# A change to a kernel

A Trainium2 kernel in raw Bass. Each change is traced through the code before it is run; then its result is given, and at the end why.

## The inputs

From the reference program:

~~~python
kernel_name = 'mk_gps_d1_gnn_r16_95bb1b'
~~~

The reference program's inputs, by name, type and shape:

~~~text
x: float32 [3125, 256]
src: int32 [100000]
dst: int32 [100000]
edge_attr_16: float32 [100000, 16]
L0_gnn_W_l: float32 [256, 256]
L0_gnn_b_l: float32 [256]
L0_gnn_W_r: float32 [256, 256]
L0_gnn_b_r: float32 [256]
L0_gnn_W_e: float32 [256, 16]
L0_gnn_att: float32 [4, 64]
L0_gnn_bias: float32 [256]
L0_mix_Wq: float32 [4, 256, 256]
L0_mix_Wk: float32 [4, 256, 256]
L0_mix_Wv: float32 [4, 256, 256]
L0_mix_Wo: float32 [4, 256, 256]
L0_mix_bo: float32 [4, 256]
L0_mix_ln1_g: float32 [4, 256]
L0_mix_ln1_b: float32 [4, 256]
L0_mix_W1: float32 [4, 256, 1024]
L0_mix_b1: float32 [4, 1024]
L0_mix_W2: float32 [4, 1024, 256]
L0_mix_b2: float32 [4, 256]
L0_mix_ln2_g: float32 [4, 256]
L0_mix_ln2_b: float32 [4, 256]
L0_ffn_Wr: float32 [256, 8]
L0_ffn_W1s: float32 [256, 1024]
L0_ffn_b1s: float32 [1024]
L0_ffn_W2s: float32 [1024, 256]
L0_ffn_b2s: float32 [256]
L0_ffn_W1p: float32 [8, 256, 1024]
L0_ffn_b1p: float32 [8, 1024]
L0_ffn_W2p: float32 [8, 1024, 256]
L0_ffn_b2p: float32 [8, 256]
~~~

## The kernel

This version passes the check below. Parts that the changes do not touch are left out, as marked.

~~~python
from contextlib import ExitStack
import numpy as np
import concourse.bass as bass
from concourse import mybir
F32 = mybir.dt.float32
I32 = mybir.dt.int32
U32 = mybir.dt.uint32
ALU = mybir.AluOpType
ACT = mybir.ActivationFunctionType
AX = mybir.AxisListType
N, D = 3125, 256
P = 125
NT = N // P
GT = 5
NG = NT // GT
GN = GT * P
KC = D // 128
# ... lines 18 to 22 left out
NTE = -(-E // TE)
# ... lines 24 to 26 left out
GH = 4
HD = D // GH
GW = HD + 2
GD = GH * GW
IG = 4
BSTEPS = 7
# ... lines 33 to 46 left out
WEIGH, SUM, ADD = 10, 11, 12
AHEAD = 3
SLOPE = 0.2
LOW = -float(2 ** 100)
MH, MD = 8, 32
FF = 1024
FC = FF // 128
QK_SCALE = float(MD) ** -0.25
EPS = 1e-5
LOWEST = -3.0e38
CONSTS = 2
class Names:
    def __init__(self, nc):
        self._nc, self._all = nc, {}
    def __getitem__(self, name):
        if name not in self._all:
            self._all[name] = self._nc.alloc_semaphore(name=name)
# ... lines 64 to 72 left out
def layer_norm(v, s, tag, n, src, dst, st, mv, ve, rstd):
    v.sem_inc(s[tag + "_seen"], 1)
    for j in range(GT):
        v.bn_stats(st[:, j, :], src(j)).then_inc(s[tag + "_stats"], 1)
    v.wait_ge(s[tag + "_stats"], GT * n + GT)
    v.sem_inc(s[tag + "_seen"], 1)
    for j in range(GT):
        v.bn_aggr(mv[:, j, :], st[:, j, :]).then_inc(s[tag + "_aggr"], 1)
    v.wait_ge(s[tag + "_aggr"], GT * n + GT)
    v.tensor_scalar(ve[:, :], mv[:, :, 1], EPS, None, ALU.add).then_inc(s[tag + "_vareps"], 1)
    v.wait_ge(s[tag + "_rstd"], n + 1)
    for j in range(GT):
        v.tensor_scalar(dst(j), src(j), mv[:, j, 0:1], rstd[:, j:j + 1],
                        ALU.subtract, ALU.mult).then_inc(s[tag + "_out"], 1)
def rstd_side(p, s, tag, n, ve, rstd, mhalf):
    p.wait_ge(s[tag + "_vareps"], n + 1)
    p.tensor_tensor(rstd[:, :], ve[:, :], mhalf[:, :], ALU.pow).then_inc(s[tag + "_rstd"], 1)
def all_stats(v, s, tag, src, st, mv, ve, ready=None):
    for t in range(NT):
        if ready and t % GT == 0:
            ready(t // GT)
        v.bn_stats(st[:, t, :], src(t)).then_inc(s[tag + "_stats"], 1)
    v.wait_ge(s[tag + "_stats"], NT)
    for t in range(NT):
        v.bn_aggr(mv[:, t, :], st[:, t, :]).then_inc(s[tag + "_aggr"], 1)
    v.wait_ge(s[tag + "_aggr"], NT)
    v.tensor_scalar(ve[:, :], mv[:, :, 1], EPS, None, ALU.add).then_inc(s[tag + "_vareps"], 1)
    v.wait_ge(s[tag + "_rstd"], 1)
def normalised(v, s, tag, g, src, dst, mv, rstd):
    for t in range(g * GT, (g + 1) * GT):
        v.tensor_scalar(dst(t), src(t), mv[:, t, 0:1], rstd[:, t:t + 1], ALU.subtract, ALU.mult).then_inc(s[tag + "_out"], 1)
def row(x, g, j):
    return x[:, g * GT + j, :] if isinstance(g, int) else x[:, bass.ds(g * GT + j, 1), :].rearrange("p a d -> p (a d)")
def picked(a, l):
    if isinstance(l, int):
        return a[l]
    return a[bass.ds(l, 1)].rearrange("a b c -> (a b) c" if len(a.shape) == 3 else "a b -> (a b)")
def mixer(nc, s, XS, ident, w, xg_d, x, xn_d, sums_d, xx_d):
    with ExitStack() as c:
        def sb(name, shape, dt=F32):
            return c.enter_context(nc.sbuf_tensor(name, shape, dt))
# ... lines 114 to 126 stand in the diff
        w2 = sb("m_w2", [128, FC, D])
        ln1 = sb("m_ln1", [128, 2, KC])
        ln2 = sb("m_ln2", [128, 2, KC])
        b1 = sb("m_b1", [128, FC])
        bias = sb("m_bias", [P, 2, D])
        ones = sb("m_ones", [128, 128])
        st = sb("m_st", [P, GT, 6])
        mv = sb("m_mv", [P, GT, 2])
# ... lines 135 to 154 stand in the diff
        pH = ps("m_pH", [128, 4, 512])
        pO0 = ps("m_pO0", [128, 512])
# ... lines 157 to 170 stand in the diff
            def load_attn(l):
                for i, name in enumerate(("Wq", "Wk", "Wv")):
                    sp.dma_start(wqkv[:, :, i * D:(i + 1) * D], chunked(picked(w[name], l))).then_inc(s["m_attn_w"], 16)
                sp.dma_start(wo[:, :, :], chunked(picked(w["Wo"], l))).then_inc(s["m_attn_w"], 16)
                sp.dma_start(ln1[:, 0, :], picked(w["ln1_g"], l)).then_inc(s["m_attn_w"], 16)
                sp.dma_start(ln1[:, 1, :], picked(w["ln1_b"], l)).then_inc(s["m_attn_w"], 16)
# ... lines 177 to 186 left out
            with sp.Fori(0, DEPTH - 1) as l:
                sp.wait_ge(s["m_o_out"], PER_O * l + OUT_ATTN(NG - 2) + GT + 2)
                load_attn(l + 1)
                sp.wait_ge(s["m_o_out"], PER_O * l + PER_O + 2)
                load_ff(l + 1)
        @block.gpsimd
        def _(p):
            p.memset(mhalf[:, :], -0.5).then_inc(s["m_const"], 1)
            p.memset(ones[:, :], 1.0).then_inc(s["m_const"], 1)
# ... lines 196 to 202 stand in the diff
            def parts_of(g):
                rows = slice(g * GN, (g + 1) * GN) if isinstance(g, int) else bass.ds(g * GN, GN)
                for n, a in enumerate((x, xn_d, sums_d)):
                    p.dma_start(parts[:, n, :, :], a[rows, :].rearrange("(t p) d -> p t d", p=P)).then_inc(s["m_parts"], 16)
            def summed(g, n):
                p.wait_ge(s["m_parts"], 48 * n + 48)
                p.sem_inc(s["m_seen"], 1)
                p.tensor_tensor(parts[:, 0, :, :], parts[:, 0, :, :], parts[:, 1, :, :], ALU.add).then_inc(s["m_sum"], 1)
                p.wait_ge(s["m_sum"], 2 * n + 1)
                p.tensor_tensor(parts[:, 0, :, :], parts[:, 0, :, :], parts[:, 2, :, :], ALU.add).then_inc(s["m_sum"], 1)
                p.wait_ge(s["m_sum"], 2 * n + 2)
# ... lines 214 to 233 stand in the diff
        @block.tensor
        def _(pe):
            def cols(g, j):
                return slice((g * GT + j) * P, (g * GT + j + 1) * P) if isinstance(g, int) else bass.ds((g * GT + j) * P, P)
            def transposes(n, src, ready, count, outs):
                pe.wait_ge(s[ready], count)
                pe.wait_ge(s["m_t_out"], n + 1)
                pe.wait_ge(s["m_o_out"], outs + 2)
                for k in range(KC):
# ... lines 243 to 273 stand in the diff
                    o = pO[(j + parity) % 2][0:P, :]
                    if (j + parity) % 2:
                        pe.wait_ge(s["m_t_out"], t_out + 1)
                    pe.wait_ge(s["m_o_out"], PER_O * l + base + j + 1)
# ... lines 278 to 280 left out
            def attn_out(l, g, base, parity):
                t_out = PER_T * l + FILL_Q[4] + 1 if g < 2 else T2(l, g - 1) + 1
                out_rows(l, base, parity, lambda k, j: HT[:, k, cols(g, j)], MO, KC, t_out)
            def mlp_out(l, g, base, parity):
                pe.wait_ge(s["m_gelu"], FC * (NG * l + g) + FC + 2)
                out_rows(l, base, parity, lambda k, j: HID[:, k, j * P:(j + 1) * P], w2, FC,
                         T2(l, min(g + 1, NG - 1)) + 1)
            def hidden(l, g):
                pe.wait_ge(s["m_t_out"], T2(l, g) + 2)
                for f in range(FC):
                    b = 2 * (f % 2)
                    pe.wait_ge(s["m_gelu"], FC * (NG * l + g) + f + 1)
                    for h, (at, n) in enumerate(HALVES):
                        for k in range(KC):
                            ins = pe.matmul(pH[:, b + h, 0:n], w1[:, k, f * 128:(f + 1) * 128], H2[:, k, at:at + n],
                                            start=(k == 0), stop=(k == KC - 1))
                    ins.then_inc(s["m_hid"], 1)
            pe.wait_ge(s["m_const"], 3)
# ... lines 299 to 331 stand in the diff
                for m in range(KC):
                    pe.wait_ge(s["m_o_out"], PER_O * l + m + 1)
                    pe.matmul(pO[m], CT[:, m, :], wo[:, m, :], start=True, stop=True).then_inc(s["m_o_full"], 1)
# ... lines 335 to 365 stand in the diff
                    for f in range(FC):
                        b = 2 * (f % 2)
                        a.wait_ge(s["m_hid"], FC * (NG * l + g) + f + 1)
                        for h, (at, n) in enumerate(HALVES):
                            ins = a.activation(HID[:, f, at:at + n], pH[:, b + h, 0:n], ACT.Gelu, bias=b1[:, f:f + 1])
                        ins.then_inc(s["m_gelu"], 1)
        @block.vector
        def _(v):
            def norm(n, src, dst):
                layer_norm(v, s, "m_ln", n, src, dst, st, mv, ve, rstd)
            def out_transposed(n, dst, ln=None):
                v.wait_ge(s["m_t_full"], n + 1)
                for k in range(KC):
                    o = dst(k).rearrange("p (j q) -> p j q", j=GT)
                    i = pT[:, GT * k:GT * k + GT, 0:P]
                    if ln is None:
                        ins = v.tensor_copy(o, i)
                    else:
                        ins = v.tensor_scalar(o, i, ln[:, 0, k:k + 1], ln[:, 1, k:k + 1], ALU.mult, ALU.add)
# ... lines 385 to 417 stand in the diff
                v.wait_ge(s["m_biased"], 2 * NG * l + n + 1)
                v.sem_inc(s["m_bias_seen"], 1)
                for j in range(GT):
                    v.wait_ge(s["m_o_full"], PER_O * l + base + j + 1)
                    x = row(XS, g, j)
                    v.tensor_tensor(x, x, pO[(j + parity) % 2][0:P, :], ALU.add).then_inc(s["m_o_out"], 1)
# ... lines 424 to 479 stand in the diff
                    v.tensor_scalar(MO[:, m, :], pO[m], rk[:, m:m + 1], None, ALU.mult).then_inc(s["m_o_out"], 1)
# ... lines 481 to 496 stand in the diff
                with v.Fori(1, NG - 1) as g:
# ... lines 498 to 504 stand in the diff
    with ExitStack() as keep:
        def kept(name, shape, dt=F32):
            return keep.enter_context(nc.sbuf_tensor(name, shape, dt))
# ... lines 508 to 512 left out
        with ExitStack() as c:
# ... lines 514 to 520 left out
            st = c.enter_context(nc.sbuf_tensor("p_st", [P, NT, 6], F32))
            mv = c.enter_context(nc.sbuf_tensor("p_mv", [P, NT, 2], F32))
            ve = c.enter_context(nc.sbuf_tensor("p_ve", [P, NT], F32))
            rstd = c.enter_context(nc.sbuf_tensor("p_rstd", [P, NT], F32))
            mhalf = c.enter_context(nc.sbuf_tensor("p_mhalf", [P, NT], F32))
            pT = c.enter_context(nc.psum_tensor("p_pT", [128, 12, 128], F32))
            pP = c.enter_context(nc.psum_tensor("p_pP", [128, 2, 2, 512], F32))
            def sb(name, shape, dt=F32):
                return c.enter_context(nc.sbuf_tensor(name, shape, dt))
# ... lines 530 to 568 left out
            def _(sp):
                sp.dma_start(ends_i[:, 0, :], g["dstT"][0:1, 0:NTE].broadcast_to([NW, NTE])).then_inc(s["i_ends"], 16)
                sp.dma_start(ends_i[:, 1, :], g["dstT"][TE - 1:TE, 0:NTE].broadcast_to([NW, NTE])).then_inc(s["i_ends"], 16)
                for q in range(2):
                    sp.dma_start(XS[:, q * GT:(q + 1) * GT, :], x[q * GN:(q + 1) * GN, :].rearrange("(t p) d -> p t d", p=P)).then_inc(s[f"p_x{q}"], 16)
# ... lines 574 to 591 left out
                sp.dma_start(xn_d.rearrange("(t p) d -> p t d", p=P), XS[:, :, :]).then_inc(s["p_stored"], 16)
# ... lines 593 to 620 left out
            def _(a):
                for q in range(2, NG):
                    a.dma_start(XS[:, q * GT:(q + 1) * GT, :], x[q * GN:(q + 1) * GN, :].rearrange("(t p) d -> p t d", p=P)).then_inc(s[f"p_x{q}"], 16)
# ... lines 624 to 631 left out
            def _(p):
                p.memset(mhalf[:, :], -0.5).then_inc(s["p_const"], 1)
# ... lines 634 to 645 left out
                for k in range(CH):
                    at = bass.IndirectOffsetOnAxis(ap=tile_i[:, k:k + 1], axis=0)
                    p.indirect_dma_start(out=dst_i[:, k, :], out_offset=None, in_=g["dst"], in_offset=at).then_inc(s["i_dst"], 16)
                    p.indirect_dma_start(out=src_i[:, k, :], out_offset=None, in_=g["src"], in_offset=at).then_inc(s["i_src"], 16)
                    if k == 4:
                        rstd_side(p, s, "p_ln", 0, ve, rstd, mhalf)
                for k in range(CH):
                    at = bass.IndirectOffsetOnAxis(ap=tile_i[:, k:k + 1], axis=0)
# ... lines 654 to 658 left out
            def _(pe):
# ... lines 660 to 662 left out
                pe.matmul(pN[:, NW:2 * NW], wide[:, 0, :], ident[0:NW, 0:NW], start=True, stop=True)
                pe.matmul(pN[:, 2 * NW:3 * NW], wide[:, 1, :], ident[0:NW, 0:NW], start=True, stop=True).then_inc(s["i_tab"], 1)
                for q in range(NG):
# ... lines 666 to 668 left out
                    for k in range(KC):
                        for j in range(GT):
                            ins = pe.transpose(pT[:, GT * k + j, 0:P], XS[:, GT * q + j, k * 128:(k + 1) * 128], ident[0:P, 0:P])
# ... lines 672 to 675 left out
                for w in range(NW):
# ... lines 677 to 684 left out
                    if 0 <= n < 2 * CH:
# ... lines 686 to 689 left out
                        pe.transpose(pX[n % 2], t[:, n % CH, :], ident[:, :]).then_inc(s["i_x"], 1)
                pe.wait_ge(s["i_any"], 2)
                pe.transpose(pN[0:2 * CH, 0:128], anyb[:, :, :].rearrange("p n c -> p (n c)"), ident[:, :]).then_inc(s["i_any_turned"], 1)
            @block.vector
            def _(v):
# ... lines 695 to 705 left out
                then(v.tensor_reduce(counts[:, :], below[:, :, :], AX.X, ALU.add))
# ... lines 707 to 709 left out
                v.tensor_scalar(wide[:, 0, :], one28[:, :], nitems[:, 0:1], None, ALU.mult).then_inc(s["i_wide"], 1)
                v.tensor_scalar(wide[:, 1, :], one28[:, :], counts[:, 1:2], None, ALU.mult).then_inc(s["i_wide"], 1)
# ... lines 712 to 733 left out
                for t in range(NT):
                    if t % GT == 0:
                        v.wait_ge(s[f"p_x{t // GT}"], 16)
                    v.bn_stats(st[:, t, :], XS[:, t, :]).then_inc(s["p_ln_stats"], 1)
                v.wait_ge(s["p_ln_stats"], NT)
                for t in range(NT):
                    v.bn_aggr(mv[:, t, :], st[:, t, :]).then_inc(s["p_ln_aggr"], 1)
                v.wait_ge(s["p_ln_aggr"], NT)
                v.tensor_scalar(ve[:, :], mv[:, :, 1], EPS, None, ALU.add).then_inc(s["p_ln_vareps"], 1)
# ... lines 743 to 763 left out
                v.tensor_tensor(dl[:, :, :], dst_f[:, :, :], base[:, :].unsqueeze(2).broadcast_to([128, CH, TE]), ALU.subtract).then_inc(s["i_dl"], 1)
                v.wait_ge(s["p_linear"], 1)
                half = by_head(attx[:, :])
                beside = (ok[:, 1, :, :], dst_f[:, :, :])
                def between(w):
# ... lines 769 to 775 left out
                    elif w == 3:
                        v.wait_ge(s["i_inside"], 2)
                        v.tensor_tensor(ok[:, 0, :, :], ok[:, 0, :, :], ok[:, 1, :, :], ALU.mult).then_inc(s["i_inside"], 1)
                    elif w == 4:
                        v.wait_ge(s["i_inside"], 3)
                        v.wait_ge(s["i_next"], 1)
                        v.tensor_tensor(ok[:, 0, :, :], ok[:, 0, :, :], dst_f[:, :, :], ALU.mult).then_inc(s["i_key"], 1)
# ... lines 783 to 799 left out
                    elif FLAGS + 2 <= w < FLAGS + 4:
                        n = w - FLAGS - 2
                        v.wait_ge(s["i_unlike"], n + 1)
                        v.tensor_scalar(beside[n], beside[n], LOW, None, ALU.mult).then_inc(s["i_breaks"], 1)
# ... lines 804 to 819 left out
        with ExitStack() as mid:
            ACC = mid.enter_context(nc.sbuf_tensor("g_acc", [WN, NW, MW], F32))
            with ExitStack() as c:
                def sb(name, shape, dt=F32):
                    return c.enter_context(nc.sbuf_tensor(name, shape, dt))
# ... lines 825 to 842 left out
                OH = sb("b_oh", [TE, 2, IG, WN])
# ... lines 844 to 946 left out
                def _(pe):
                    def slot(i, base, t):
# ... lines 949 to 1009 left out
                        elif tau == 4:
                            pe.wait_ge(s["c_fade"], n)
                            row = OH[0:1, (t - SUM) % 2, 0, :]
# ... lines 1013 to 1018 left out
                def _(a):
                    def slot(i, base, t):
# ... lines 1021 to 1030 left out
                        if exists(base, t, -WEIGH):
                            ts = (t - WEIGH) % RING
                            of, m = PCX[:, ts // BSTEPS, :, :, :], M[:, t % 2, :, :]
                            first = IG * (ts % BSTEPS)
# ... lines 1035 to 1150 left out
            with ExitStack() as c:
                def sb(name, shape, dt=F32):
                    return c.enter_context(nc.sbuf_tensor(name, shape, dt))
# ... lines 1154 to 1159 left out
                S = sb("e_s", [WN, NW, D])
# ... lines 1161 to 1232 left out
                def _(v):
# ... lines 1234 to 1273 left out
                    for n in range(2):
                        at = slice(n * HALF, (n + 1) * HALF)
                        half = S[:, at, :]
                        hd = half.rearrange("p w (h d) -> p w h d", h=GH)
                        summed = ACC[:, at, 0:GD].rearrange("p w (h d) -> p w h d", h=GH)[:, :, :, 0:HD]
# ... lines 1279 to 1285 left out
BS = 256
# ... lines 1287 to 1290 left out
def experts(nc, s, XS, ident, w, out, xg_d, y_d, xx_d):
    with ExitStack() as c:
        def sb(name, shape, dt=F32):
            return c.enter_context(nc.sbuf_tensor(name, shape, dt))
        def ps(name, shape):
            return c.enter_context(nc.psum_tensor(name, shape, F32))
        HT = sb("f_ht", [128, KC, N])
# ... lines 1298 to 1303 left out
        HID = sb("f_hid", [128, 2, FC, BS])
# ... lines 1305 to 1310 left out
        ones = sb("f_ones", [P, P])
        st = sb("f_st", [P, NT, 6])
        mv = sb("f_mv", [P, NT, 2])
        ve = sb("f_ve", [P, NT])
        rstd = sb("f_rstd", [P, NT])
        mhalf = sb("f_mhalf", [P, NT])
# ... lines 1317 to 1335 left out
        before = sb("f_before", [P, BLOCKS, EXPERTS])
# ... lines 1337 to 1341 left out
        pH = ps("f_pH", [128, 4, 512])
# ... lines 1343 to 1359 left out
        def _(sp):
# ... lines 1361 to 1373 left out
            for g in range(NG):
                tiles, nodes = slice(g * GT, (g + 1) * GT), slice(g * GN, (g + 1) * GN)
# ... lines 1376 to 1554 left out
        def _(v):
# ... lines 1556 to 1563 left out
            def whole(g):
                tiles = XS[:, g * GT:(g + 1) * GT, :]
# ... lines 1566 to 1682 left out
def gps_layer(nc, a, out):
    with ExitStack() as c:
        zone = c.enter_context(nc.sbuf_tensor("XS", [128, NT * D], F32))
        XS = zone[0:P, :].rearrange("p (t d) -> p t d", d=D)
        ident = c.enter_context(nc.sbuf_tensor("ident", [128, 128], F32))
# ... lines 1688 to 1712 left out
def laid_out(inputs):
    a = {n: np.asarray(v) for n, v in inputs.items()}
    tiles = NTE + 1
# ... lines 1716 to 1745 left out
~~~

## The check

Each version is built for the chip and then run in the instruction-level simulator with its race detector on. The run must end, and the outputs must be finite and agree with the reference within bounds. A version can fail by a data race, a semaphore race, a deadlock, NaN or inf, wrong values, a read of memory that it has not written, or a refusal by the build. The simulator fills memory that was never written with NaN and refuses most reads of bytes that still belong to an earlier tile.

## Change 1, to the kernel above

~~~diff
--- before.py
+++ after.py
@@ -114,13 +114,13 @@
         def ps(name, shape):
             return c.enter_context(nc.psum_tensor(name, shape, F32))
         KK = sb("m_kk", [P, NT, D])
-        VV = sb("m_vv", [P, NT, D])
+        KE = sb("m_ke", [P, NT, D])
         HT = sb("m_ht", [128, KC, N])
         H2 = sb("m_h2", [128, KC, GN])
         N2 = sb("m_n2", [P, GT, D])
         HID = sb("m_hid", [128, FC, GN])
         QE = sb("m_qe", [P, 2, GT, D])
-        QN = sb("m_qn", [P, GT, D])
+        QH = HID[0:P, :, :].rearrange("p f n -> p (f n)")[:, 0:3 * GT * D].rearrange("p (g j d) -> p g j d", g=3, d=D)
         wqkv = sb("m_wqkv", [128, KC, 3 * D])
         wo = sb("m_wo", [128, KC, D])
         w1 = sb("m_w1", [128, KC, FF])
@@ -135,20 +135,23 @@
         ve = sb("m_ve", [P, GT])
         rstd = sb("m_rstd", [P, GT])
         mhalf = sb("m_mhalf", [P, NT])
-        st0 = sb("m_st0", [P, NT, 6])
-        mv0 = sb("m_mv0", [P, NT, 2])
-        ve0 = sb("m_ve0", [P, NT])
-        rstd0 = sb("m_rstd0", [P, NT])
+        st0 = sb("m_st0", [P, NG - 1, GT, 6])
+        mv0 = sb("m_mv0", [P, NG - 1, GT, 2])
+        ve0 = sb("m_ve0", [P, NG - 1, GT])
+        rstd0 = sb("m_rstd0", [P, NG - 1, GT])
         zero = sb("m_zero", [128, D])
         parts = sb("m_parts", [P, 3, GT, D])
-        qmax = sb("m_qmax", [P, GT, MH])
+        qmax = sb("m_qmax", [P, GT * MH])
         qsum = sb("m_qsum", [P, GT * MH])
-        qrec = sb("m_qrec", [P, GT * MH])
+        qrec = sb("m_qrec", [P, NG, GT * MH])
         KM = sb("m_kmax", [P, D])
-        KG = sb("m_kgroup", [P, D])
+        KG = sb("m_kgroup", [P, 2, D])
         KS = sb("m_ksum", [P, GT, D])
+        KX = KS
         kcol = sb("m_kcol", [128, KC])
         kdiag = sb("m_kdiag", [128, KC, 128])
+        KH = sb("m_kh", [128, KC, D])
+        KB = sb("m_kb", [128, KC, D])
         CT = sb("m_ct", [128, KC, 128])
         rk = sb("m_rk", [128, KC])
         MO = sb("m_mo", [128, KC, D])
@@ -157,14 +160,21 @@
         pT = ps("m_pT", [128, 12, 128])
         pO = (pO0[:, 0:D], pT[:, 10:12, :].rearrange("p a b -> p (a b)"))
         block = c.enter_context(nc.Block())
+        def queries(g):
+            return QE[:, g, :, :] if g < 2 else QH[:, g - 2, :, :]
+        def by_heads(a):
+            return a.rearrange("p j (h d) -> p (j h) d", h=MH)
         PER_T, PER_O = 15, 52
-        FILL_Q = (4, 6, 7, 8, 9)
-        FILL_LN1 = (0, 1, 2, 3, 5)
+        FILL_LN1 = (0, 1, 2, 3, 4)
+        FILL_Q = (5, 6, 7, 8, 9)
+        LN1_DONE = (5, 15, 25, 35, 40)
+        TILES = 2 * NT
+        ROWS_OF = lambda u: (u + 2) % 4
         T2 = lambda l, g: PER_T * l + 10 + g
         OUT_FIRST, OUT_LAST = 2, 47
         OUT_ATTN = lambda g: 7 + 10 * g
         OUT_MLP = lambda g: 12 + 10 * g
-        KM_STEPS = NG + 1
+        KX_STEPS = NG + 2
         ATTN_DMAS, FF_DMAS = 7, 6
         @block.sync
         def _(sp):
@@ -196,7 +206,8 @@
             p.memset(CT[:, :, :], 0.0).then_inc(s["m_const"], 1)
             p.memset(zero[:, :], 0.0).then_inc(s["m_zero"], 1)
             p.wait_ge(s["m_const"], 3)
-            rstd_side(p, s, "m_ln0", 0, ve0, rstd0, mhalf)
+            for g in range(NG - 1):
+                rstd_side(p, s, "m_ln0", g, ve0[:, g, :], rstd0[:, g, :], mhalf[:, 0:GT])
             p.wait_ge(s["m_zero"], 1)
             p.dma_start(xg_d.rearrange("(c p) d -> p c d", p=128),
                         zero[:, :].unsqueeze(1).broadcast_to([128, xg_d.shape[0] // 128, D])).then_inc(s["m_zeroed"], 16)
@@ -214,20 +225,33 @@
                 p.sem_inc(s["m_seen"], 1)
                 rows = slice(g * GN, (g + 1) * GN) if isinstance(g, int) else bass.ds(g * GN, GN)
                 p.dma_start(xx_d[rows, :].rearrange("(t p) d -> p t d", p=P), parts[:, 0, :, :]).then_inc(s["m_xx"], 16)
-            parts_of(NG - 1)
-            summed(NG - 1, 0)
-            p.wait_ge(s["m_xx"], 16)
+            parts_of(0)
+            summed(0, 0)
             with p.Fori(0, DEPTH) as l:
+                rstd_side(p, s, "m_ln", 2 * NG * l, ve, rstd, mhalf[:, 0:GT])
                 p.wait_ge(s["m_xx"], 16 * l + 16)
                 p.sem_inc(s["m_seen"], 1)
-                parts_of(l)
-                summed(l, l + 1)
-                for g in range(1, NG):
+                parts_of(l + 1)
+                def q_norm(g):
+                    p.wait_ge(s["m_qrec"], NG * l + g + 1)
+                    q = by_heads(queries(g))
+                    p.tensor_tensor(q, q, qrec[:, g, :].unsqueeze(2).broadcast_to([P, GT * MH, MD]), ALU.mult).then_inc(s["m_qn"], 1)
+                def k_sum(g):
                     p.wait_ge(s["m_kexp"], NG * l + g + 1)
                     if g > 1:
                         p.wait_ge(s["m_ks"], (NG - 1) * l + g - 1)
-                    p.tensor_tensor(KS[:, :, :], KK[:, 0:GT, :] if g == 1 else KS[:, :, :], KK[:, g * GT:(g + 1) * GT, :], ALU.add).then_inc(s["m_ks"], 1)
-                with p.Fori(0, 2 * NG) as n:
+                    p.tensor_tensor(KS[:, :, :], KE[:, 0:GT, :] if g == 1 else KS[:, :, :], KE[:, g * GT:(g + 1) * GT, :], ALU.add).then_inc(s["m_ks"], 1)
+                q_norm(0)
+                k_sum(1)
+                q_norm(1)
+                k_sum(2)
+                summed(l + 1, l + 1)
+                q_norm(2)
+                k_sum(3)
+                q_norm(3)
+                k_sum(4)
+                q_norm(4)
+                with p.Fori(1, 2 * NG) as n:
                     rstd_side(p, s, "m_ln", 2 * NG * l + n, ve, rstd, mhalf[:, 0:GT])
             p.wait_ge(s["m_xx"], 16 * NG)
             p.wait_ge(s["m_zeroed"], 16)
@@ -243,31 +267,38 @@
                     for j in range(GT):
                         ins = pe.transpose(pT[:, GT * k + j, 0:P], src(j)[:, k * 128:(k + 1) * 128], ident[0:P, 0:P])
                 ins.then_inc(s["m_t_full"], 1)
-            def qkv(l, g, tiles):
+            def projected(l, n, g, tiles):
                 for j in tiles:
-                    t = NT * l + g * GT + j
-                    b = 2 * ((g * GT + j) % 2)
-                    pe.wait_ge(s["m_qkv_act"], t + (g == 0 and j == 0))
-                    pe.wait_ge(s["m_qkv_dve"], t + (g == 0 and j == 0))
+                    u = NT * n + g * GT + j
+                    if u >= 4:
+                        pe.wait_ge(s["m_kq_act"], TILES * l + u - 3)
                     for k in range(KC):
-                        pe.matmul(pH[0:P, b, 0:256], HT[:, k, cols(g, j)], wqkv[:, k, 0:256], start=(k == 0), stop=(k == KC - 1))
-                    for k in range(KC):
-                        ins = pe.matmul(pH[0:P, b + 1, 0:512], HT[:, k, cols(g, j)], wqkv[:, k, 256:768],
+                        ins = pe.matmul(pH[0:P, ROWS_OF(u), 0:D], HT[:, k, cols(g, j)], wqkv[:, k, (1 - n) * D:(2 - n) * D],
                                         start=(k == 0), stop=(k == KC - 1))
-                    ins.then_inc(s["m_qkv_full"], 1)
+                    ins.then_inc(s["m_kq_full"], 1)
             def context(l, g, first, last):
                 pe.wait_ge(s["m_kexp"], NG * l + g + 1)
                 for j in range(GT):
                     f, e = first and j == 0, last and j == GT - 1
-                    k_, v_ = row(KK, g, j), row(VV, g, j)
+                    n_, k_ = row(KK, g, j), row(KE, g, j)
+                    for m in range(KC):
+                        ins = pe.matmul(pH[:, m, 0:D], n_[:, m * 128:(m + 1) * 128], k_, start=f, stop=e)
+                if last:
+                    ins.then_inc(s["m_moment"], 1)
+                    pe.wait_ge(s["m_kq_act"], TILES * l + TILES)
+                    pe.wait_ge(s["m_ks"], (NG - 1) * l + NG - 1)
+                    for j in range(GT):
+                        ins = pe.matmul(pH[:, 2, 0:D], ones[0:P, :], KS[:, j, :], start=(j == 0), stop=(j == GT - 1))
+                    ins.then_inc(s["m_ksums"], 1)
+                    for m in range(KC):
+                        for j in range(GT):
+                            pe.matmul(pO0[:, m:m + 1], KS[:, j, m * 128:(m + 1) * 128], ones[0:P, 0:1], start=(j == 0), stop=(j == GT - 1))
+                    pe.wait_ge(s["m_kh"], KC * l + KC)
                     for m in range(KC):
                         half = slice(m * 128, (m + 1) * 128)
-                        pe.matmul(pH[:, m, 0:128], v_[:, half], k_[:, half], start=f, stop=e)
-                if last:
-                    pe.wait_ge(s["m_ks"], (NG - 1) * l + NG - 1)
-                    for m in range(KC):
-                        for j in range(GT):
-                            ins = pe.matmul(pH[:, 2 + m, 0:1], KS[:, j, m * 128:(m + 1) * 128], ones[0:P, 0:1], start=(j == 0), stop=(j == GT - 1))
+                        for k in range(KC):
+                            ins = pe.matmul(pH[:, 3, half], wqkv[:, k, 512 + m * 128:512 + (m + 1) * 128], KH[:, k, half],
+                                            start=(k == 0), stop=(k == KC - 1))
                     ins.then_inc(s["m_ctx"], 1)
             def out_rows(l, base, parity, lhs, rhs, chunks, t_out):
                 for j in range(GT):
@@ -299,33 +330,53 @@
             with pe.Fori(0, DEPTH) as l:
                 pe.wait_ge(s["m_attn_w"], 16 * ATTN_DMAS * l + 16 * ATTN_DMAS)
                 def ln1_turned(g):
-                    transposes(PER_T * l + FILL_LN1[g], lambda j: row(KK, g, j), "m_ln_out", 50 * l + 25, PER_O * l)
+                    transposes(PER_T * l + FILL_LN1[g], lambda j: row(KK, g, j), "m_ln_out", 50 * l + LN1_DONE[g], PER_O * l)
                 def q_turned(g):
-                    transposes(PER_T * l + FILL_Q[g], lambda j: QN[:, j, :], "m_qn", NG * l + g + 1, PER_O * l)
+                    transposes(PER_T * l + FILL_Q[g], lambda j: queries(g)[:, j, :], "m_qn", NG * l + g + 1, PER_O * l)
+                def k_max_turned():
+                    pe.wait_ge(s["m_kmax"], l + 1)
+                    for k in range(KC):
+                        ins = pe.transpose(pO0[:, k * 128:k * 128 + P], KM[:, k * 128:(k + 1) * 128], ident[0:P, 0:P])
+                    ins.then_inc(s["m_kturned"], 1)
+                def k_max_rows():
+                    pe.wait_ge(s["m_kdiag"], KC * l + KC)
+                    for k in range(KC):
+                        ins = pe.matmul(pO0[0:P, 256 + k * 128:256 + (k + 1) * 128], ones[:, 0:P], kdiag[:, k, :], start=True, stop=True)
+                    ins.then_inc(s["m_kmax_rows"], 1)
                 ln1_turned(0)
                 ln1_turned(1)
-                for g in range(NG):
-                    qkv(l, g, (0, 1))
-                    if g + 2 < NG:
-                        ln1_turned(g + 2)
-                    qkv(l, g, (2, 3))
-                    if g:
-                        q_turned(g - 1)
-                    qkv(l, g, (4,))
-                pe.wait_ge(s["m_kmax"], KM_STEPS * l + NG + 1)
-                for k in range(KC):
-                    ins = pe.transpose(pO0[:, k * 128:k * 128 + P], KM[:, k * 128:(k + 1) * 128], ident[0:P, 0:P])
-                ins.then_inc(s["m_kturned"], 1)
-                pe.wait_ge(s["m_kdiag"], KC * l + KC)
-                for k in range(KC):
-                    ins = pe.matmul(pO0[0:P, 256 + k * 128:256 + (k + 1) * 128], ones[:, 0:P], kdiag[:, k, :], start=True, stop=True)
-                ins.then_inc(s["m_kmax_rows"], 1)
-                pe.wait_ge(s["m_qkv_act"], NT * l + NT + 1)
-                pe.wait_ge(s["m_qkv_dve"], NT * l + NT + 1)
-                for g in range(NG):
-                    if g == NG - 1:
-                        q_turned(4)
-                    context(l, g, g == 0, g == NG - 1)
+                projected(l, 0, 0, (0, 1))
+                ln1_turned(2)
+                projected(l, 0, 0, (2, 3, 4))
+                projected(l, 0, 1, (0, 1))
+                ln1_turned(3)
+                projected(l, 0, 1, (2, 3, 4))
+                projected(l, 0, 2, (0, 1))
+                ln1_turned(4)
+                projected(l, 0, 2, (2, 3, 4))
+                projected(l, 0, 3, range(GT))
+                projected(l, 0, 4, range(GT))
+                projected(l, 1, 0, (0, 1, 2, 3))
+                k_max_turned()
+                projected(l, 1, 0, (4,))
+                projected(l, 1, 1, (0,))
+                k_max_rows()
+                projected(l, 1, 1, (1, 2, 3, 4))
+                projected(l, 1, 2, range(GT))
+                projected(l, 1, 3, (0, 1, 2))
+                q_turned(0)
+                projected(l, 1, 3, (3, 4))
+                projected(l, 1, 4, range(GT))
+                q_turned(1)
+                pe.wait_ge(s["m_kq_act"], TILES * l + TILES - 2)
+                context(l, 0, True, False)
+                context(l, 1, False, False)
+                q_turned(2)
+                context(l, 2, False, False)
+                context(l, 3, False, False)
+                q_turned(3)
+                context(l, 4, False, True)
+                q_turned(4)
                 pe.wait_ge(s["m_ct"], 8 * l + 8)
                 pe.wait_ge(s["m_t_out"], PER_T * l + FILL_Q[4] + 2)
                 pe.wait_ge(s["m_ksub"], NG * l + NG)
@@ -335,31 +386,54 @@
                 pe.wait_ge(s["m_o_out"], PER_O * l + 4)
                 attn_out(l, 0, OUT_FIRST, 0)
                 attn_out(l, 1, OUT_ATTN(0), 1)
-                transposes(T2(l, 0), lambda j: N2[:, j, :], "m_ln_out", 50 * l + 30, PER_O * l + OUT_ATTN(0) + GT)
+                transposes(T2(l, 0), lambda j: N2[:, j, :], "m_ln_out", 50 * l + 45, PER_O * l + OUT_ATTN(0) + GT)
                 pe.wait_ge(s["m_ff_w"], 16 * FF_DMAS * l + 16 * FF_DMAS)
                 for g in range(NG - 1):
                     if g:
                         attn_out(l, g + 1, OUT_ATTN(g), 1)
                     hidden(l, g)
-                    transposes(T2(l, g + 1), lambda j: N2[:, j, :], "m_ln_out", 50 * l + 10 * g + 35, PER_O * l + OUT_ATTN(g) + GT)
+                    transposes(T2(l, g + 1), lambda j: N2[:, j, :], "m_ln_out", 50 * l + 10 * g + 50, PER_O * l + OUT_ATTN(g) + GT)
                     mlp_out(l, g, OUT_MLP(g), 0)
                 hidden(l, NG - 1)
                 mlp_out(l, NG - 1, OUT_LAST, 1)
         @block.scalar
         def _(a):
             with a.Fori(0, DEPTH) as l:
+                def rows_out(n, g, tiles):
+                    for j in tiles:
+                        u = NT * n + g * GT + j
+                        a.wait_ge(s["m_kq_full"], TILES * l + u + 1)
+                        a.activation(queries(g)[:, j, :] if n else row(KE, g, j), pH[0:P, ROWS_OF(u), 0:D], ACT.Copy).then_inc(s["m_kq_act"], 1)
+                def q_exp(g):
+                    a.wait_ge(s["m_qless"], NG * l + g + 1)
+                    a.activation(queries(g), queries(g), ACT.Exp, scale=QK_SCALE).then_inc(s["m_qexp"], 1)
+                def k_exp(g):
+                    a.wait_ge(s["m_ksub"], NG * l + g + 1)
+                    kg = KE[:, g * GT:(g + 1) * GT, :]
+                    a.activation(kg, kg, ACT.Exp, scale=QK_SCALE).then_inc(s["m_kexp"], 1)
                 for g in range(NG):
-                    for j in range(GT):
-                        b = 2 * ((g * GT + j) % 2)
-                        a.wait_ge(s["m_qkv_full"], NT * l + g * GT + j + 1)
-                        a.activation(row(KK, g, j), pH[0:P, b + 1, 0:256], ACT.Copy)
-                        a.activation(row(VV, g, j), pH[0:P, b + 1, 256:512], ACT.Copy).then_inc(s["m_qkv_act"], 1)
-                    a.wait_ge(s["m_qkv_dve"], NT * l + g * GT + GT + 1)
-                    a.activation(QE[:, g % 2, :, :], QE[:, g % 2, :, :], ACT.Exp, scale=QK_SCALE).then_inc(s["m_qexp"], 1)
-                with a.Fori(0, NG) as g:
-                    a.wait_ge(s["m_ksub"], NG * l + g + 1)
-                    kg = KK[:, bass.ds(g * GT, GT), :]
-                    a.activation(kg, kg, ACT.Exp, scale=QK_SCALE).then_inc(s["m_kexp"], 1)
+                    rows_out(0, g, range(GT))
+                rows_out(1, 0, range(GT))
+                rows_out(1, 1, (0, 1, 2, 3))
+                q_exp(0)
+                rows_out(1, 1, (4,))
+                k_exp(0)
+                rows_out(1, 2, (0, 1))
+                k_exp(1)
+                rows_out(1, 2, (2, 3))
+                q_exp(1)
+                rows_out(1, 2, (4,))
+                rows_out(1, 3, (0, 1, 2))
+                k_exp(2)
+                rows_out(1, 3, (3,))
+                q_exp(2)
+                rows_out(1, 3, (4,))
+                rows_out(1, 4, (0, 1, 2))
+                k_exp(3)
+                rows_out(1, 4, (3, 4))
+                q_exp(3)
+                k_exp(4)
+                q_exp(4)
                 a.wait_ge(s["m_ff_w"], 16 * FF_DMAS * l + 16 * FF_DMAS)
                 with a.Fori(0, NG) as g:
                     a.wait_ge(s["m_o_full"], PER_O * l + 10 * g + 7)
@@ -385,33 +459,37 @@
                 ins.then_inc(s["m_t_out"], 1)
             def group_cols(g):
                 return lambda k: HT[:, k, g * GN:(g + 1) * GN] if isinstance(g, int) else HT[:, k, bass.ds(g * GN, GN)]
-            def q_tile(l, g, j):
-                t = NT * l + g * GT + j
-                b = 2 * ((g * GT + j) % 2)
-                v.wait_ge(s["m_qkv_full"], t + 1)
-                q = pH[0:P, b, 0:256].rearrange("p (h d) -> p h d", h=MH)
-                v.tensor_reduce(qmax[:, j, :], q, AX.X, ALU.max).then_inc(s["m_qmax"], 1)
-                v.wait_ge(s["m_qmax"], t + 1)
-                v.tensor_tensor(QE[:, g % 2, j, :].rearrange("p (h d) -> p h d", h=MH), q,
-                                qmax[:, j, :].unsqueeze(2).broadcast_to([P, MH, MD]), ALU.subtract).then_inc(s["m_qkv_dve"], 1)
+            def q_less(l, g):
+                v.wait_ge(s["m_kq_act"], TILES * l + NT + g * GT + GT)
+                v.tensor_reduce(qmax[:, :], by_heads(queries(g)), AX.X, ALU.max).then_inc(s["m_qmax"], 1)
+                v.wait_ge(s["m_qmax"], NG * l + g + 1)
+                v.tensor_tensor(by_heads(queries(g)), by_heads(queries(g)), qmax[:, :].unsqueeze(2).broadcast_to([P, GT * MH, MD]),
+                                ALU.subtract).then_inc(s["m_qless"], 1)
             def k_max(l, g):
-                v.wait_ge(s["m_qkv_act"], NT * l + g * GT + GT + 1)
-                kg = KK[:, g * GT:(g + 1) * GT, :] if isinstance(g, int) else KK[:, bass.ds(g * GT, GT), :]
-                v.tensor_reduce(KG[:, :], kg.rearrange("p j d -> p d j"), AX.X, ALU.max).then_inc(s["m_kgroup"], 1)
-                v.wait_ge(s["m_kgroup"], NG * l + g + 1)
-                v.wait_ge(s["m_kmax"], KM_STEPS * l + g + 1)
-                v.tensor_tensor(KM[:, :], KM[:, :], KG[:, :], ALU.max).then_inc(s["m_kmax"], 1)
-            def q_exp(g):
-                return QE[:, g % 2, :, :].rearrange("p j (h d) -> p (j h) d", h=MH)
+                v.wait_ge(s["m_kq_act"], TILES * l + g * GT + GT)
+                if g > 1:
+                    v.wait_ge(s["m_kx"], KX_STEPS * l + g - 1)
+                v.tensor_tensor(KX[:, :, :], KE[:, 0:GT, :] if g == 1 else KX[:, :, :], KE[:, g * GT:(g + 1) * GT, :], ALU.max).then_inc(s["m_kx"], 1)
+            def k_max_folded(l, n):
+                v.wait_ge(s["m_kx"], KX_STEPS * l + NG - 2 + n)
+                a, b = ((KX[:, 0:2, :], KX[:, 2:4, :]), (KX[:, 0, :], KX[:, 1, :]), (KX[:, 0, :], KX[:, 4, :]))[n]
+                v.tensor_tensor(a, a, b, ALU.max).then_inc(s["m_kx"], 1)
+            def k_max_last(l):
+                v.wait_ge(s["m_kq_act"], TILES * l + NT)
+                last = KE[:, (NG - 1) * GT:, :]
+                v.tensor_tensor(KG[:, :, :], last[:, 0:2, :], last[:, 2:4, :], ALU.max).then_inc(s["m_kgroup"], 1)
+                v.wait_ge(s["m_kx"], KX_STEPS * l + NG + 1)
+                v.tensor_tensor(KX[:, 0, :], KX[:, 0, :], last[:, 4, :], ALU.max).then_inc(s["m_kx"], 1)
+                v.wait_ge(s["m_kgroup"], 2 * l + 1)
+                v.tensor_tensor(KG[:, 0, :], KG[:, 0, :], KG[:, 1, :], ALU.max).then_inc(s["m_kgroup"], 1)
+                v.wait_ge(s["m_kgroup"], 2 * l + 2)
+                v.wait_ge(s["m_kx"], KX_STEPS * l + KX_STEPS)
+                v.tensor_tensor(KM[:, :], KX[:, 0, :], KG[:, 0, :], ALU.max).then_inc(s["m_kmax"], 1)
             def q_sum(l, g):
                 v.wait_ge(s["m_qexp"], NG * l + g + 1)
-                v.tensor_reduce(qsum[:, :], q_exp(g), AX.X, ALU.add).then_inc(s["m_qsum"], 1)
+                v.tensor_reduce(qsum[:, :], by_heads(queries(g)), AX.X, ALU.add).then_inc(s["m_qsum"], 1)
                 v.wait_ge(s["m_qsum"], NG * l + g + 1)
-                v.reciprocal(qrec[:, :], qsum[:, :]).then_inc(s["m_qrec"], 1)
-            def q_norm(l, g):
-                v.wait_ge(s["m_qrec"], NG * l + g + 1)
-                v.tensor_tensor(QN[:, :, :].rearrange("p j (h d) -> p (j h) d", h=MH), q_exp(g),
-                                qrec[:, :].unsqueeze(2).broadcast_to([P, GT * MH, MD]), ALU.mult).then_inc(s["m_qn"], 1)
+                v.reciprocal(qrec[:, g, :], qsum[:, :]).then_inc(s["m_qrec"], 1)
             def add_rows(l, g, base, parity, which, n):
                 x = XS[:, g * GT:(g + 1) * GT, :] if isinstance(g, int) else XS[:, bass.ds(g * GT, GT), :]
                 v.tensor_tensor(x, x, bias[:, which, :].unsqueeze(1).broadcast_to([P, GT, D]), ALU.add).then_inc(s["m_biased"], 1)
@@ -424,56 +502,93 @@
             def norm_after(l, g, n, base, dst):
                 v.wait_ge(s["m_o_out"], PER_O * l + base + GT + 2)
                 norm(n, lambda j: row(XS, g, j), dst)
-            for name, k in (("m_t_out", 1), ("m_o_out", 2), ("m_gelu", 2), ("m_qkv_act", 1), ("m_qkv_dve", 1)):
+            for name, k in (("m_t_out", 1), ("m_o_out", 2), ("m_gelu", 2)):
                 v.sem_inc(s[name], k)
-            all_stats(v, s, "m_ln0", lambda t: XS[:, t, :], st0, mv0, ve0)
-            for g in range(NG):
-                normalised(v, s, "m_ln0", g, lambda t: XS[:, t, :], lambda t: KK[:, t, :], mv0, rstd0)
-            v.wait_ge(s["m_ln0_out"], NT)
-            v.sem_inc(s["m_ln_out"], NT)
+            def first_stats(g):
+                for j in range(GT):
+                    v.bn_stats(st0[:, g, j, :], XS[:, g * GT + j, :]).then_inc(s["m_ln0_stats"], 1)
+                v.wait_ge(s["m_ln0_stats"], GT * g + GT)
+                for j in range(GT):
+                    v.bn_aggr(mv0[:, g, j, :], st0[:, g, j, :]).then_inc(s["m_ln0_aggr"], 1)
+                v.wait_ge(s["m_ln0_aggr"], GT * g + GT)
+                v.tensor_scalar(ve0[:, g, :], mv0[:, g, :, 1], EPS, None, ALU.add).then_inc(s["m_ln0_vareps"], 1)
+            def first_norm(g):
+                v.wait_ge(s["m_ln0_rstd"], g + 1)
+                if g:
+                    v.sem_inc(s["m_ln_out"], GT)
+                for j in range(GT):
+                    v.tensor_scalar(row(KK, g, j), XS[:, g * GT + j, :], mv0[:, g, j, 0:1], rstd0[:, g, j:j + 1],
+                                    ALU.subtract, ALU.mult).then_inc(s["m_ln_out"], 1)
+            first_stats(0)
+            for g in range(1, NG - 1):
+                first_stats(g)
+                first_norm(g - 1)
+            first_norm(NG - 2)
             with v.Fori(0, DEPTH) as l:
                 v.wait_ge(s["m_attn_w"], 16 * ATTN_DMAS * l + 16 * ATTN_DMAS)
-                v.memset(KM[:, :], LOWEST).then_inc(s["m_kmax"], 1)
-                out_transposed(PER_T * l + FILL_LN1[0], group_cols(0), ln1)
-                out_transposed(PER_T * l + FILL_LN1[1], group_cols(1), ln1)
-                for g in range(NG):
-                    q_tile(l, g, 0)
-                    if g:
-                        k_max(l, g - 1)
-                    q_tile(l, g, 1)
-                    if g:
-                        q_sum(l, g - 1)
-                    if g + 2 < NG:
-                        out_transposed(PER_T * l + FILL_LN1[g + 2], group_cols(g + 2), ln1)
-                    q_tile(l, g, 2)
-                    if g:
-                        q_norm(l, g - 1)
-                    q_tile(l, g, 3)
-                    if g:
-                        out_transposed(PER_T * l + FILL_Q[g - 1], group_cols(g - 1))
-                    q_tile(l, g, 4)
-                k_max(l, 4)
+                def ln1_out(g):
+                    out_transposed(PER_T * l + FILL_LN1[g], group_cols(g), ln1)
+                def q_out(g):
+                    out_transposed(PER_T * l + FILL_Q[g], group_cols(g))
+                def k_less(g):
+                    if g == 0:
+                        v.wait_ge(s["m_kmax_rows"], l + 1)
+                        v.sem_inc(s["m_k_seen"], 1)
+                    kg = KE[:, g * GT:(g + 1) * GT, :]
+                    v.tensor_tensor(kg, kg, pO0[0:P, 256:512].unsqueeze(1).broadcast_to([P, GT, D]), ALU.subtract).then_inc(s["m_ksub"], 1)
+                ln1_out(0)
+                ln1_out(1)
+                v.wait_ge(s["m_o_out"], PER_O * l + 2)
+                norm(2 * NG * l, lambda j: row(XS, NG - 1, j), lambda j: row(KK, NG - 1, j))
+                ln1_out(2)
+                ln1_out(3)
+                k_max(l, 1)
+                ln1_out(4)
+                k_max(l, 2)
+                k_max(l, 3)
+                for n in range(3):
+                    k_max_folded(l, n)
+                k_max_last(l)
                 v.wait_ge(s["m_kturned"], l + 1)
                 v.tensor_reduce(kcol[:, :], pO0[:, 0:D].rearrange("p (k n) -> p k n", k=KC)[:, :, 0:P], AX.X, ALU.max).then_inc(s["m_kcol"], 1)
                 v.wait_ge(s["m_kcol"], l + 1)
                 for k in range(KC):
                     v.tensor_scalar(kdiag[:, k, :], ident[:, :], kcol[:, k:k + 1], None, ALU.mult).then_inc(s["m_kdiag"], 1)
-                v.wait_ge(s["m_kmax_rows"], l + 1)
-                v.wait_ge(s["m_qkv_act"], NT * l + NT + 1)
+                q_less(l, 0)
+                k_less(0)
+                k_less(1)
+                q_less(l, 1)
+                q_sum(l, 0)
+                k_less(2)
+                q_less(l, 2)
+                q_sum(l, 1)
+                k_less(3)
+                q_out(0)
+                q_less(l, 3)
+                q_sum(l, 2)
+                k_less(4)
+                q_out(1)
+                q_less(l, 4)
+                q_sum(l, 3)
+                q_out(2)
+                q_sum(l, 4)
+                q_out(3)
+                q_out(4)
+                v.wait_ge(s["m_ksums"], l + 1)
+                for k in range(KC):
+                    v.tensor_scalar(KB[:, k, :], pH[:, 2, 0:D], ln1[:, 1, k:k + 1], None, ALU.mult).then_inc(s["m_kb"], 1)
+                v.wait_ge(s["m_moment"], l + 1)
+                v.wait_ge(s["m_kb"], KC * l + KC)
                 v.sem_inc(s["m_k_seen"], 1)
-                kmax_rows = pO0[0:P, 256:512].unsqueeze(1).broadcast_to([P, GT, D])
-                with v.Fori(0, NG) as g:
-                    kg = KK[:, bass.ds(g * GT, GT), :]
-                    v.tensor_tensor(kg, kg, kmax_rows, ALU.subtract).then_inc(s["m_ksub"], 1)
-                q_sum(l, 4)
-                q_norm(l, 4)
-                out_transposed(PER_T * l + FILL_Q[4], group_cols(4))
+                for k in range(KC):
+                    v.scalar_tensor_tensor(out=KH[:, k, :], in0=pH[:, k, 0:D], scalar=ln1[:, 0, k:k + 1], in1=KB[:, k, :],
+                                           op0=ALU.mult, op1=ALU.add).then_inc(s["m_kh"], 1)
                 v.wait_ge(s["m_ctx"], l + 1)
-                v.reciprocal(rk[:, :], pH[:, 2:4, 0]).then_inc(s["m_rk"], 1)
+                v.reciprocal(rk[:, :], pO0[:, 0:KC]).then_inc(s["m_rk"], 1)
                 for m in range(KC):
                     for b in range(4):
                         r = slice(32 * b, 32 * b + 32)
-                        v.tensor_copy(CT[r, m, 32 * b:32 * b + 32], pH[r, m, 32 * b:32 * b + 32]).then_inc(s["m_ct"], 1)
+                        v.tensor_copy(CT[r, m, 32 * b:32 * b + 32], pH[r, 3, m * 128 + 32 * b:m * 128 + 32 * b + 32]).then_inc(s["m_ct"], 1)
                 v.wait_ge(s["m_rk"], l + 1)
                 for m in range(KC):
                     v.wait_ge(s["m_o_full"], PER_O * l + m + 1)
@@ -481,16 +596,16 @@
                 v.wait_ge(s["m_ff_w"], 16 * FF_DMAS * l + 16 * FF_DMAS)
                 to_n2, to_h2 = (lambda j: N2[:, j, :]), (lambda k: H2[:, k, :])
                 add_rows(l, 0, OUT_FIRST, 0, 0, 0)
-                norm_after(l, 0, 10 * l, OUT_FIRST, to_n2)
+                norm_after(l, 0, 10 * l + 1, OUT_FIRST, to_n2)
                 add_rows(l, 1, OUT_ATTN(0), 1, 0, 1)
                 out_transposed(T2(l, 0), to_h2, ln2)
                 def ln1_after(g):
-                    norm_after(l, g, 10 * l + 2 * g + 2, OUT_MLP(g), lambda j: row(KK, g, j))
+                    norm_after(l, g, 10 * l + 2 * g + 3, OUT_MLP(g), lambda j: row(KK, g, j))
                 def ff_group(g, first):
                     if not first:
                         add_rows(l, g + 1, OUT_ATTN(g), 1, 0, 2 * g + 1)
                         ln1_after(g - 1)
-                    norm_after(l, g + 1, 10 * l + 2 * g + 1, OUT_ATTN(g), to_n2)
+                    norm_after(l, g + 1, 10 * l + 2 * g + 2, OUT_ATTN(g), to_n2)
                     out_transposed(T2(l, g + 1), to_h2, ln2)
                     add_rows(l, g, OUT_MLP(g), 0, 1, 2 * g + 2)
                 ff_group(0, True)
@@ -498,7 +613,6 @@
                     ff_group(g, False)
                 ln1_after(NG - 2)
                 add_rows(l, NG - 1, OUT_LAST, 1, 1, 2 * NG - 1)
-                norm_after(l, NG - 1, 10 * l + 9, OUT_LAST, lambda j: row(KK, NG - 1, j))
 def graph_attention(nc, s, zone, XS, ident, x, xn_d, g, sums_d, scratch):
     key_d, dl_d, eat_d, ea_d, xl_d, wl_d, breaks_d, any_d = (scratch[n] for n in ("key", "dl", "eat", "ea", "xl", "wl", "breaks", "any"))
     by_head = lambda a: a.rearrange("p (h d) -> p h d", h=GH)
~~~

### Trace

1. The diff, hunk by hunk.
   - Buffers: `VV` becomes `KE`. `QN` goes. `QH` is a view of `HID`.
   - Constants: `st0`/`mv0`/`ve0`/`rstd0` are per group, `qrec` is per group, `KG` doubles, `KX` is `KS`, `KH` and `KB` are new. `FILL_*`, `LN1_DONE`, `TILES`, `ROWS_OF` and `KX_STEPS` change.
   - Pool: four `m_ln0` rstd steps, `parts_of(0)` ahead, `q_norm` and `k_sum` interleaved, `rstd_side` for n=0 moved up.
   - PE: `projected` (K, then Q) through four `pH` banks. `context` forms moments, `m_ksums`, column sums in `pO0`, and waits for `m_kh`. The fill order is new.
   - ACT: `rows_out`, `q_exp`, `k_exp` interleaved.
   - DVE: `q_less`, `k_max`, `k_less`, `q_out`, `KB`/`KH`, `rk` from `pO0`, renumbered norms.

2. Space. `QN` frees 5120 B, and the stats tensors free 200 B. `qrec` adds 640, `KG` 1024, `KH` and `KB` 4096. The net is +440 B per partition. The printed tensors live in the mixer sum to about 204,900 B, against about 212,992 B usable (the Trainium skill's SBUF page). `QH` takes 3840 of the 5000 columns of `HID`. No refusal appears here.

3. `m_ln_out`. `first_norm` brings it to 5, 15, 25, 35. The norm with n=0 in the loop brings it to 40, and ten norms a layer give 50. For l=1, `KK` group 0 comes from n=3 of layer 0: 35+20=55=50+5, which is `LN1_DONE[0]`. Groups 1, 2, 3 (n=5, 7, 9) give 65, 75, 85. The second norms need 45 and 50+10g, which match n=1 and n=2g+2. The counts hold.

4. `KX` counts. `k_max` for g=1, 2, 3 gives 3. The folds wait for 3, 4, 5. `k_max_last` waits for 6 and raises the count to 7, equal to `KX_STEPS`. `KS` shares these bytes, but `k_sum(1)` waits for `m_kexp`, which follows `m_ksub`, `m_kmax_rows` and `m_kmax`. Closed.

5. `pH` banks. Tile u uses bank (u+2)%4 and waits for `m_kq_act` at u-3, so the reader of tile u-4 is done. Tiles 48 and 49 sit in banks 2 and 3, so `context` on banks 0 and 1 is safe after 48 reads. Bank 2 is written only after all 50. Tiles 0 to 3 of the next layer follow `mlp_out`, which waits for every gelu. Closed.

6. `HID` against `QH`. ACT writes `QH` in the next layer after `m_kq_full` from a PE instruction issued behind `mlp_out`, and the Trainium skill's TensorE page states that matmuls complete in program order. The gelus follow `m_hid`, behind all of PE's query transposes. Closed.

7. `rk` now reads `pO0[:, 0:KC]`, and PE later overwrites `pO[0]`. PE waits for `m_ct` at 8l+8, raised by DVE copies issued after the reciprocal. DVE is a strict FIFO. Is a later increment proof that the earlier read is over? In that queue the read, the reciprocal's input, is over before eight further copies finish. No fault is found here.

8. New operands. `scalar_tensor_tensor` has one PSUM tensor input (`pH`), one SBUF tensor and an SBUF scalar, which is legal. The algebra holds: `KH` = gain × moment + bias × key sums, then Wv transposed times `KH`. `projected` takes columns 256:512 for K and 0:256 for Q.

9. Progress through layer 0, DVE against PE, ACT and Pool. PE reaches tile 28, turns `KM` after `m_kmax`, then tiles 29 and 30, then waits for `m_kdiag`, which DVE gives after `m_kturned`. DVE runs `q_less(0)` (`m_kq_act` 30), `k_less(0)`, `k_less(1)`, `q_less(1)` (35). ACT passes `q_exp(0)`, tile 34, `k_exp(0)`, `k_exp(1)`, `q_exp(1)`. Pool does `q_norm(0)`. PE does `q_turned(0)` after tile 42, and DVE takes it at `q_out(0)`. Then come `q_less(3)` at 45, `k_less(4)`, `q_out(1)` after tile 49, `q_less(4)` at 50. ACT finishes through `q_exp(4)`. Everything moves this far.

10. The tail of the interleave. PE's order is:
    `q_turned(2)`, `context(l, 2, ...)`, `context(l, 3, ...)`, `q_turned(3)`, `context(l, 4, False, True)`, `q_turned(4)`.
    With `last` true, `context` holds `pe.wait_ge(s["m_kh"], KC * l + KC)` before its final matmuls. At l=0 it needs `m_kh` at 2.
    DVE's order is:
    `q_out(2)`, `q_sum(l, 4)`, `q_out(3)`, `q_out(4)`, `v.wait_ge(s["m_ksums"], l + 1)`, `KB`, `KH` with `.then_inc(s["m_kh"], 1)`.

11. Can `q_out(4)` pass before `q_turned(4)`? It calls `out_transposed(PER_T * l + FILL_Q[4], ...)`, which starts with `v.wait_ge(s["m_t_full"], n + 1)`. With n=9 it needs 10. `transposes` raises `m_t_full` once a call. Before the last `context`, PE has made five calls for `ln1_turned` and four for `q_turned(0..3)`, 9 in all. The tenth is `q_turned(4)`, behind the wait for `m_kh`. No other printed line raises `m_t_full`.

12. Could `m_kh` come from elsewhere? It is a new name, incremented only by the two `scalar_tensor_tensor` instructions, which DVE reaches only after `q_out(4)`. So DVE waits for `m_t_full` 10 with 9 present, and PE waits for `m_kh` 2 with 0 present. Each queue is in order, so neither passes. The Trainium skill's hang page names this an unsatisfiable set of semaphore waits.

13. Does the old code explain the order? It ran `q_turned(4)` before the last `context`, and `context` waited for no DVE product made after `out_transposed(FILL_Q[4])`. The new `m_kh` wait and the moved `q_turned(4)` close the cycle.

14. Remaining places. Pool's group sums and `summed(l + 1, l + 1)` count 5 in all, matching `m_xx` at 16·NG. `q_norm(4)` needs only `m_qrec`, given by `q_sum(l, 4)`. These neither break nor mend the cycle.

15. Weighing. No earlier race, unwritten read or illegal operand was found, and the values would be right if the run ended. The cycle between `m_kh` and `m_t_full` is met in layer 0 on every schedule. The forecast is a deadlock, with PE inside the last `context` and DVE at `q_out(4)`.

Verdict before the run: it deadlocks (chance of passing: 2 in 100).

### Result

The version failed with a data race.

~~~text
RaceCondition: Single-core race (core 0)
READ(m_ht) without proper synchronization with prior op WRITE(m_ht) which is DVE instruction #2226, but this READ is only synchronized with DVE instructions through #2224.
Prior Instruction I-7918 : DVE TensorScalarPtr wait:S[m_t_full]>=R[DVE_tmp_7915] out=[dt.float32@m_ht_set+2500:[[6250, 128], [1, 625]]] in=[dt.float32@m_pT_set:[[1536, 128], [128, 5], [1, 125]], dt.float32@m_ln1_set:[[4, 128], [1, 1]], dt.float32@m_ln1_set+2:[[4, 128], [1, 1]]] op0=AluOpType.mult reverse0=False op1=AluOpType.add reverse1=False apply_transpose=False is_tensor_scalar_addr=False is_scalar_tensor_tensor=False is_tensor_tensor_scan=False negate_second_output=False 
Current Instruction I-6286 :  PE Matmult wait:S[m_kq_act]>=R[PE_tmp_6283] out=[dt.float32@m_pH_set+1024:[[2048, 125], [1, 256]]] in=[dt.float32@m_wqkv_set+256:[[1536, 128], [1, 256]], dt.float32@m_ht_set+2500:[[6250, 128], [1, 125]]] start_tensor_calc=True stop_tensor_calc=False tile_size=(128, 128) tile_position=(0, 0) 
~~~

## Trying a fix

The DVE write is `ln1_out(4)`, its `m_ht` offset 2500 being 4 times 625; the PE read is `projected(l, 0, 4, ...)`, whose tile waits only for `m_kq_act`. `transposes` waits until the previous output is done, so `ln1_turned(4)` covers groups 0 to 3, never 4. The old `m_qkv_dve` wait that covered it was removed. PE needs `m_t_out` at `FILL_LN1[4] + 2`, just before that group. Behind this lies the cycle of steps 10 to 12: `q_out(4)` must follow the `KH` products, which keeps PE's new order. Also, in `first_norm` the `sem_inc` for group 3 can run while group 2's operations are in flight, so `m_ln_out` can stand at 20 + 5 before they are done. As a precaution it can wait for `LN1_DONE[g - 1]`.

~~~diff
--- before.py
+++ after.py
@@ -356,4 +356,5 @@
                 projected(l, 0, 2, (2, 3, 4))
                 projected(l, 0, 3, range(GT))
+                pe.wait_ge(s["m_t_out"], PER_T * l + FILL_LN1[4] + 2)
                 projected(l, 0, 4, range(GT))
                 projected(l, 1, 0, (0, 1, 2, 3))
@@ -516,4 +517,5 @@
                 v.wait_ge(s["m_ln0_rstd"], g + 1)
                 if g:
+                    v.wait_ge(s["m_ln_out"], LN1_DONE[g - 1])
                     v.sem_inc(s["m_ln_out"], GT)
                 for j in range(GT):
@@ -574,5 +576,4 @@
                 q_sum(l, 4)
                 q_out(3)
-                q_out(4)
                 v.wait_ge(s["m_ksums"], l + 1)
                 for k in range(KC):
@@ -584,4 +585,5 @@
                     v.scalar_tensor_tensor(out=KH[:, k, :], in0=pH[:, k, 0:D], scalar=ln1[:, 0, k:k + 1], in1=KB[:, k, :],
                                            op0=ALU.mult, op1=ALU.add).then_inc(s["m_kh"], 1)
+                q_out(4)
                 v.wait_ge(s["m_ctx"], l + 1)
                 v.reciprocal(rk[:, :], pO0[:, 0:KC]).then_inc(s["m_rk"], 1)
~~~

`m_t_out` starts at 1, so 6 in layer 0 means that output 4 is written; DVE reaches it with `m_kq_act` at 10, which PE has already fed. `KH` then needs only `m_ksums` and `m_moment`, both ahead of PE's wait, and `q_out(4)` follows `q_turned(4)`. The waits for 5, 15 and 25 count finished DVE work. No space or total changes. The risk is another race in the tail that the old stop hid, so a pass is likely but not sure. Chance of passing: 80 in 100.

The patched version failed with a data race.

~~~text
RaceCondition: Single-core race (core 0)
WRITE(m_qsum) without proper synchronization with prior op READ(m_qsum) which is DVE instruction #2266, but this WRITE is only synchronized with DVE instructions through #2265.
Prior Instruction I-8054 : DVE Reciprocal wait:S[m_qsum]>=R[DVE_tmp_8029] out=[dt.float32@m_qrec_set+120:[[200, 125], [1, 40]]] in=[dt.float32@m_qsum_set:[[40, 125], [1, 40]]]  update:S[m_qrec]++1
Current Instruction I-8061 : DVE TensorReduce wait:S[m_qexp]>=R[DVE_tmp_8047] out=[dt.float32@m_qsum_set:[[40, 125], [1, 40]]] in=[dt.float32@m_hid_set+2560:[[5000, 125], [32, 40], [1, 32]]] op=AluOpType.add axis=AxisListType.X  update:S[m_qsum]++1
~~~

### A second try, on top of the first

The `m_ht` race is gone and DVE has reached the tail; the message shows another fault, which the first one hid. The `Reciprocal` that writes `m_qrec` at 120, 3 times 40, belongs to `q_sum(l, 3)` and is #2266. The `TensorReduce` of `q_sum(l, 4)` overwrites its input `qsum`, with DVE known only through #2265. Earlier groups get a later completion from `q_less`, whose wait for `m_qmax` stands between two sums. The change leaves only `q_out(2)` between the last two; its `m_t_full` goes back through `m_qn` to reciprocal 2 at most, and `m_qexp` to `q_less(l, 4)`. With one `qsum` buffer for all groups, a repair has to supply completion of the previous reciprocal. Waiting in `q_sum` for `m_qrec` at `NG * l + g` covers every pair; group 0 is ordered through `m_ctx`.

~~~diff
--- before.py
+++ after.py
@@ -489,4 +489,6 @@
             def q_sum(l, g):
                 v.wait_ge(s["m_qexp"], NG * l + g + 1)
+                if g:
+                    v.wait_ge(s["m_qrec"], NG * l + g)
                 v.tensor_reduce(qsum[:, :], by_heads(queries(g)), AX.X, ALU.add).then_inc(s["m_qsum"], 1)
                 v.wait_ge(s["m_qsum"], NG * l + g + 1)
~~~

After `q_sum(l, 3)` of layer 0, `m_qrec` reaches 4, exactly what group 4 now awaits, so the read of `qsum` is over before the overwrite. The awaited reciprocals stand earlier in DVE's own queue, so no cycle arises, and the next increment follows the wait. The remaining tail, `KB`, `KH`, `q_out(4)` and `rk`, has waits on every reused buffer by the printed lines, yet it has not run until now, and neither has layer 1. Chance of passing: 80 in 100.

The patched version passed the check.

The pass confirms the three ordering repairs together and that the moved `q_out(4)` lets the run end; it was not run on a chip. Only the `q_sum` wait was tested by itself, as the sole difference between the last two runs; the hunks of the first try were run only together, and no message asked for the `first_norm` wait. The patch cures the fault. Its waits at groups 1 and 2 of `first_norm` and 1 to 3 of `q_sum` only repeat order that waits already in between give. `KH` also waits for DVE's own `m_kb`, `KC * l + KC`.

## Why change 1 failed

The rule is in the Trainium skill's overview: engines run in parallel and are ordered only by semaphores. Before the change, `q_turned(1)`, with `FILL_Q[1]` = 6, also waited for 7 ahead of `qkv(l, 4, ...)`. A chip can be harmed: PE may read unwritten `HT` columns in layer 0, or the previous layer's queries later. No chip run shows it.

The `qsum` fault has a rule of its own: in this check, queue order on DVE does not order an overwrite after an earlier read; a wait or an explicit drain has to show that the reader, or a later DVE instruction, completed. The old `q_norm` gave it for every pair, since it stood on DVE and waited for `m_qrec` at `NG * l + g + 1`. The change moved that wait to Pool. Whether a chip would go wrong there is not shown. The skill's VectorE page describes a gap in which the pipe empties, but adds that a next operation that is not held starts earlier, so the gap is no proof of safety.

The trace in hindsight. No step followed `HT` from `ln1_out` to `projected`. Step 5 checked only the `pH` banks, and step 9 passed PE through tile 29 without asking what orders its reads of `HT`. Listing PE's `m_t_out` waits against the count that group 4 needs would have shown the gap. Nor did a step ask what frees `qsum` between two sums once `q_norm` had left DVE. Step 3 checked the totals of `m_ln_out` but not whether the `sem_inc` of group 3 could stand in for increments of group 2 still in flight; by the code it could not, since PE's wait for 25 stands behind its wait for `m_t_out` at 2, which `ln1_out(0)` gives after all of `first_norm`, and no message reported it. Both races come before the cycle, so step 15's "No earlier race, unwritten read or illegal operand was found" was unfounded.

The cycle in steps 10 to 13 stands on the code: `m_t_full` has 9 of 10, and `m_kh` has 0 of 2. Step 15 ranked it first only because the races were missed. It was never run, since a race stopped the failing version first. The patched version breaks it by placing `q_out(4)` after the `KH` products, and ran to its end.

To carry over. When a change reorders pipeline fills, list for each group, the last above all, the consumer's wait that proves the producer's write finished. A wait borrowed from the next group's transpose does not exist for the final group. When work moves to another engine, list also the buffers whose reuse its waits protected.
